# A change to a kernel

A Trainium2 kernel in raw Bass. Each change is traced through the code before it is run; then its result is given, and at the end why.

## The inputs

From the reference program:

~~~python
kernel_name = 'mk_conv_preact_d1_conv_nhwc768_9e1717'
_drawn_inputs = setup_inputs
def setup_inputs(seed: int = 0):
    np.random.seed(seed)
    _w = jnp.asarray
    def _rec_inputs():
        import jax
        import jax.numpy as jnp
        _gk = jax.random.key(seed)
        x = -0.0001538 + 1 * jax.random.normal(jax.random.fold_in(_gk, 1), (8, 32, 32, 768), jnp.float32)
        return x
    x = _rec_inputs()
    def _L0_conv_setup():
        import jax, jax.numpy as jnp
        import numpy as np
        B, Hs, Ws, DIM = (8, 32, 32, 768)
        NH, HD = (12, 64)
        def get_rel_pos(size, rel_pos):
            coords = jnp.arange(size)[:, None] - jnp.arange(size)[None, :] + (size - 1)
            return rel_pos[coords]
        key = jax.random.key(seed)
        ks = jax.random.split(key, 7)
        inv = 1.0 / np.sqrt(DIM)
        return {'x': jax.random.normal(ks[0], (B, Hs, Ws, DIM), jnp.float32), 'qkv_w': jax.random.normal(ks[1], (3 * DIM, DIM), jnp.float32) * inv, 'qkv_b': jax.random.normal(ks[2], (3 * DIM,), jnp.float32) * 0.02, 'proj_w': jax.random.normal(ks[3], (DIM, DIM), jnp.float32) * inv, 'proj_b': jax.random.normal(ks[4], (DIM,), jnp.float32) * 0.02, 'rel_pos_h': jax.random.normal(ks[5], (2 * Hs - 1, HD), jnp.float32) * 0.02, 'rel_pos_w': jax.random.normal(ks[6], (2 * Ws - 1, HD), jnp.float32) * 0.02}
    _L0_conv_all = _L0_conv_setup()
    _L0_conv_in = {k: v for k, v in _L0_conv_all.items() if k in ('qkv_w', 'qkv_b', 'proj_w', 'proj_b', 'rel_pos_h', 'rel_pos_w', )}
    del _L0_conv_all
    return {
        "x": x,
        "L0_conv_qkv_w": _L0_conv_in["qkv_w"],
        "L0_conv_qkv_b": _L0_conv_in["qkv_b"],
        "L0_conv_proj_w": _L0_conv_in["proj_w"],
        "L0_conv_proj_b": _L0_conv_in["proj_b"],
        "L0_conv_rel_pos_h": _L0_conv_in["rel_pos_h"],
        "L0_conv_rel_pos_w": _L0_conv_in["rel_pos_w"],
    }
def setup_inputs(seed=0):
    import zlib
    import numpy as np
    out = dict(_drawn_inputs(seed))
    spreads = {}
    factors = {'L0_conv_qkv_b': 2.739,
     'L0_conv_proj_b': 2.841,
     'L0_conv_rel_pos_h': 3.294,
     'L0_conv_rel_pos_w': 2.838}
    for name, (base, spread) in spreads.items():
        noise = np.random.default_rng([zlib.crc32(name.encode()), seed]).standard_normal(out[name].shape)
        drawn = base * np.exp(spread * noise) if base else spread * noise
        out[name] = jnp.asarray(drawn.astype(out[name].dtype))
    for name, factor in factors.items():
        out[name] = (out[name] * factor).astype(out[name].dtype)
    return out
~~~

## The kernel

This version passes the check below. Parts that the changes do not touch are left out, as marked.

~~~python
from contextlib import ExitStack
import numpy as np
import concourse.bass as bass
from concourse import mybir
F32 = mybir.dt.float32
F32R = mybir.dt.float32r
ACT = mybir.ActivationFunctionType
ALU = mybir.AluOpType
AX_X = mybir.AxisListType.X
P = 128
B, HS, WS, C = 8, 32, 32, 768
T = HS * WS
HALF = T // 2
NH, D = 12, 64
NPAIR = NH // 2
NIT = B * NPAIR
CB = C // P
KB = T // P
NREL = 2 * HS - 1
GROUP = C // 32
# ... lines 21 to 26 stand in the diff
    QK = 2 * CB
    VN = C // 2
    VG = 2 * (HALF // P)
    NG = QK + VG
    BANKS, SLOTS = 5, 4
    with ExitStack() as ctx:
        sb = lambda name, shape, dt: ctx.enter_context(nc.sbuf_tensor(name, shape, dt))
        sem = lambda name: ctx.enter_context(nc.semaphore(name))
# ... lines 35 to 52 left out
        ps = ctx.enter_context(nc.psum_tensor("ps_qkv", [P, BANKS, HALF], F32))
        ps_stat = ctx.enter_context(nc.psum_tensor("ps_stat", [P, HALF], F32))
        w_stage = x_raw[:, :, :].rearrange("p k t -> p (k t)")
        consts_in = sem("p1_consts_in")
# ... lines 57 to 66 left out
        qk_stored = [sem(f"qk_stored{i}") for i in range(SLOTS)]
        v_stored = [sem(f"v_stored{i}") for i in range(SLOTS)]
# ... lines 69 to 72 left out
        def _(sp):
# ... lines 74 to 83 left out
            def image(i, last):
                for h in range(2):
# ... lines 86 to 96 left out
                    for g in range(VG):
                        sp.wait_ge(v_out, VG + n * VG + g + 1)
# ... lines 99 to 105 stand in the diff
                sp.wait_ge(qk_stored[s], 32 * 2 * B * QK // SLOTS)
                sp.wait_ge(v_stored[s], 16 * 2 * B * VG // SLOTS)
        @block.scalar
        def _(act):
# ... lines 110 to 122 left out
            def image(i, last):
                split_hi(2 * i + 1, 1)
                for h in range(2):
                    n = 2 * i + h
                    if h == 1 and not last:
# ... lines 128 to 147 stand in the diff
        def _(dve):
            dve.wait_ge(consts_in, 32)
            nc.vector.tensor_scalar(bias[:, CB:QK], bias[:, CB:QK], SCALE, None, ALU.mult).then_inc(dve_step, 1)
# ... lines 151 to 177 left out
            def reciprocal_deviation(i):
                base = 1 + i * STEPS + 2 * CB + 3
                dve.wait_ge(gvar_ps, i + 1)
                nc.vector.tensor_scalar(gvar[:, :], ps_stat[:, 0:2], EPS, None, ALU.add).then_inc(var_ready, 1)
                dve.wait_ge(std_ready, i + 1)
# ... lines 183 to 189 stand in the diff
                dve.wait_ge(x_hi_done, n + 1)
                nc.vector.tensor_tensor(x_lo[:, h], xh, words(x_hi[:, h]), ALU.subtract).then_inc(x_lo_done, 1)
            def image(i, last):
                normalise(2 * i + 1, 1, i)
                for h in range(2):
                    n = 2 * i + h
                    if h == 1 and not last:
                        normalise(2 * i + 2, 0, i + 1)
                    for g in range(QK):
                        s = g % SLOTS
                        if h == 0 and g == 6 and not last:
                            statistics(i + 1)
                        if h == 0 and g == 11 and not last:
                            group_variance(i + 1)
                        dve.wait_ge(hi_out, n * QK + g + 1)
                        nc.vector.scalar_tensor_tensor(out_lo[:, s, :], ps[:, g % BANKS, :], bias[:, g:g + 1],
                                                       words(out_hi[:, s, :]), ALU.add, ALU.subtract).then_inc(lo_out, 1)
                    if h == 0 and not last:
                        reciprocal_deviation(i + 1)
            statistics(0)
# ... lines 210 to 216 stand in the diff
        def _(pe):
            def group_average(done, ready, col, i):
                pe.wait_ge(ready, i + 1)
                nc.tensor.matmul(ps_stat[:, 0:2], mean4[:, :], col, start=True, stop=True).then_inc(done, 1)
            def image(i, last):
                for h in range(2):
                    n = 2 * i + h
                    pe.wait_ge(x_lo_done, n + 1)
                    for g in range(NG):
# ... lines 226 to 249 left out
                        if h == 0 and not last and g == QK - 2:
                            group_average(gmean_ps, part_mean, moments[:, :], i + 1)
                        if h == 0 and not last and g == QK + 2:
                            group_average(gvar_ps, part_var, spread[:, 0:2], i + 1)
# ... lines 254 to 263 stand in the diff
    with ExitStack() as ctx:
        sb = lambda name, shape, dt: ctx.enter_context(nc.sbuf_tensor(name, shape, dt))
        pb = lambda name, shape: ctx.enter_context(nc.psum_tensor(name, shape, F32))
        sem = lambda name: ctx.enter_context(nc.semaphore(name))
        two = lambda name, shape, dt: [sb(f"{name}{i}", shape, dt) for i in range(2)]
        q_hi = two("q_hi", [P, 2, T], F32R)
        q_lo = two("q_lo", [P, 2, T], F32R)
        q_max = two("q_max", [P, 2, T], F32R)
        k_hi = two("k_hi", [P, 2, T], F32R)
        k_lo = two("k_lo", [P, 2, T], F32R)
        v = two("v", [P, KB, P], F32)
        qp_hi = sb("qp_hi", [P, T], F32R)
        qp_lo = sb("qp_lo", [P, T], F32R)
        rel_hi = sb("rel_hi", [P, 2, P], F32R)
        rel_lo = sb("rel_lo", [P, 2, P], F32R)
# ... lines 279 to 290 stand in the diff
        ps_o = pb("ps_o", [P, T])
        aux = pb("aux", [P, T])
        own = [slice(0, D), slice(D, P)]
# ... lines 294 to 315 stand in the diff
            for a, table in enumerate(rel_tables):
                for e in range(2):
                    sp.dma_start(offs[own[e], 0, a * P + e * D:a * P + e * D + NREL], table).then_inc(consts_in, 16)
# ... lines 319 to 321 left out
            def load_qp(n):
                sp.dma_start(words(qp_hi[:, :]), q_hi_d[n]).then_inc(qp_in, 16)
                sp.dma_start(words(qp_lo[:, :]), q_lo_d[n]).then_inc(qp_in, 16)
            def load_heads(n, s):
                for dst, src in ((q_hi, q_hi_d), (k_hi, k_hi_d), (q_lo, q_lo_d), (k_lo, k_lo_d)):
                    for e in range(2):
                        sp.dma_start(words(dst[s][own[e], e, :]), src[n][own[e], :]).then_inc(heads_in, 16)
                sp.dma_start(v[s][:, :, :], v_pairs[n]).then_inc(heads_in, 16)
            def store_offs(n):
                sp.wait_ge(offs_out, 4 * (n + 1))
                for a in range(2):
                    sp.dma_start(rel_scratch[a], offs[:, a, :]).then_inc(offs_stored, 16)
            def load_rel(n):
                sp.wait_ge(offs_stored, 32 * (n + 1))
                for a, rows in enumerate((h_rows, w_rows)):
                    for e in range(2):
                        src = bass.AP(rel_scratch.tensor, (a * P + e * D) * T, [[T, HS], [T + WS, HS], [1, WS]])
                        sp.dma_start(rel[rows[e], :].rearrange("p (a b) -> p a b", b=WS), src).then_inc(rel_in, 16)
            def load_max_rows(n, s):
                sp.wait_ge(max_t_done, n + 1)
# ... lines 342 to 404 stand in the diff
            act.wait_ge(consts_in, 16 * 7)
            nc.scalar.activation(rel_hi[:, :, :], offs[:, 0, 0:2 * P], ACT.Identity).then_inc(consts_out, 1)
# ... lines 407 to 512 stand in the diff
            def offsets(n):
                pe.wait_ge(qp_in, 32 * (n + 1))
# ... lines 515 to 521 stand in the diff
                        if a == 0:
                            moving = q[:, half * HALF:(half + 1) * HALF]
                        else:
                            moving = q[:, :].rearrange("p (h w) -> p w h", w=WS)[:, half * WS // 2:(half + 1) * WS // 2, :]
                        mm = nc.tensor.matmul(aux[:, half * HALF:(half + 1) * HALF], table[:, a, :], moving,
# ... lines 527 to 554 stand in the diff
                    for half in range(2):
                        cols = slice(half * HALF, (half + 1) * HALF)
                        mm = nc.tensor.matmul(ps_s[:, e, cols], k[s][:, e, keys], q[s][:, e, cols],
                                              start=(j == 0), stop=(j == 2))
# ... lines 559 to 565 stand in the diff
                                          start=(kb == 0), stop=(kb == KB - 1))
# ... lines 567 to 616 stand in the diff
            values(NIT - 1, 1, KB - 1, 1)
            denominators(NIT - 1)
def project_out(nc, x_t, o_pairs, w_t, v_bias_cols, bias_cols, out_t):
    with ExitStack() as ctx:
        sb = lambda name, shape, dt: ctx.enter_context(nc.sbuf_tensor(name, shape, dt))
        sem = lambda name: ctx.enter_context(nc.semaphore(name))
# ... lines 623 to 632 left out
        ps = ctx.enter_context(nc.psum_tensor("ps_y", [P, CB, HALF], F32))
# ... lines 634 to 638 left out
        y_stored = [sem(f"y_stored{i}") for i in range(CB)]
        block = ctx.enter_context(nc.Block())
        @block.sync
        def _(sp):
# ... lines 643 to 651 left out
            def image(i, last):
                for h in range(2):
                    n = 2 * i + h
                    for g in range(CB):
                        sp.wait_ge(y_done, n * CB + g + 1)
                        sp.dma_start(out_t[i, g * P:(g + 1) * P, h * HALF:(h + 1) * HALF], y[:, g, :]).then_inc(y_stored[g], 16)
# ... lines 658 to 664 stand in the diff
                sp.wait_ge(y_stored[g], 16 * 2 * B)
        @block.scalar
# ... lines 667 to 683 left out
        def _(dve):
# ... lines 685 to 687 left out
            def split_lo(n, h):
                for k in range(CB):
                    dve.wait_ge(o_hi_done, n * CB + k + 1)
                    op = nc.vector.scalar_tensor_tensor(o_lo[:, h, k, :], o_raw[:, h, k, :], v_bias[:, k:k + 1],
                                                        words(o_hi[:, h, k, :]), ALU.add, ALU.subtract)
                op.then_inc(o_lo_done, 1)
            def finish(i, n, h):
                for g in range(CB):
# ... lines 696 to 710 stand in the diff
        def _(pe):
            pe.wait_ge(w_lo_done, 1)
            def image(i, first):
                for h in range(2):
                    n = 2 * i + h
                    pe.wait_ge(o_lo_done, n + 1)
                    for g in range(CB):
                        if not (first and h == 0):
                            pe.wait_ge(y_done, (n - 1) * CB + g + 1)
                        cols = slice(g * P, (g + 1) * P)
                        for k in range(CB):
                            for j, (w, o) in enumerate(((w_hi, o_hi), (w_hi, o_lo), (w_lo, o_hi))):
                                mm = nc.tensor.matmul(ps[:, g, :], w[:, k, cols], o[:, h, k, :],
                                                      start=(k == 0 and j == 0), stop=(k == CB - 1 and j == 2))
                        mm.then_inc(block_done, 1)
            image(0, True)
            with pe.Fori(1, B) as i:
                image(i, False)
def build(nc, io):
    scratch = lambda name, shape: nc.dram_tensor(name, shape, F32, kind="Internal").ap()
    qk_hi = [scratch(f"{n}_hi_d", (NIT, P, T)) for n in "qk"]
# ... lines 732 to 743 stand in the diff
    q = np.arange(P) // PER_GROUP
    token = np.arange(T)
    j = np.arange(HS)[:, None]
# ... lines 747 to 751 left out
def kernel(x, L0_conv_qkv_w, L0_conv_qkv_b, L0_conv_proj_w, L0_conv_proj_b, L0_conv_rel_pos_h, L0_conv_rel_pos_w):
    import concourse.bacc as bacc
    from concourse.bass_utils import run_bass_kernel_spmd
    cols = lambda v: np.ascontiguousarray(np.asarray(v).reshape(-1, P).T)
# ... lines 756 to 768 left out
    io = {n: nc.dram_tensor(n, a.shape, F32, kind="ExternalInput").ap() for n, a in arrays.items()}
    io["out_t"] = nc.dram_tensor("out_t", (B, C, T), F32, kind="ExternalOutput").ap()
# ... lines 771 to 774 left out
~~~

## The check

Each version is built for the chip and then run in the instruction-level simulator with its race detector on. The run must end, and the outputs must be finite and agree with the reference within bounds. A version can fail by a data race, a semaphore race, a deadlock, NaN or inf, wrong values, a read of memory that it has not written, or a refusal by the build. The simulator fills memory that was never written with NaN and refuses most reads of bytes that still belong to an earlier tile.

## Change 1, to the kernel above

~~~diff
--- before.py
+++ after.py
@@ -21,6 +21,8 @@
 PER_GROUP = GROUP // CB
 EPS = 1e-5
 SCALE = float(D) ** -0.5
+def positive(value):
+    return not isinstance(value, int) or value > 0
 def words(ap):
     return ap.bitcast(F32)
 def project_qkv(nc, x_t, w_t, bias_cols, group_mean, qk_hi, qk_lo, v_rows):
@@ -99,7 +101,8 @@
                         kb, c = h * (HALF // P) + g // 2, g % 2
                         dst = v_rows[i, c * (NPAIR // 2):(c + 1) * (NPAIR // 2), :, kb, :].rearrange("j p d -> p j d")
                         sp.dma_start(dst, out_v[:, g % SLOTS, :].rearrange("p (j d) -> p j d", d=P)).then_inc(v_stored[g % SLOTS], 16)
-            with sp.Fori(0, B - 1) as i:
+            image(0, False)
+            with sp.Fori(1, B - 1) as i:
                 image(i, False)
             image(B - 1, True)
             for s in range(SLOTS):
@@ -128,20 +131,23 @@
                         split_hi(2 * i + 2, 0)
                     for g in range(QK):
                         s = g % SLOTS
-                        act.wait_ge(qk_stored[s], 32 * (n * (QK // SLOTS) + g // SLOTS))
+                        if positive(32 * (n * (QK // SLOTS) + g // SLOTS)):
+                            act.wait_ge(qk_stored[s], 32 * (n * (QK // SLOTS) + g // SLOTS))
                         act.wait_ge(group_done, n * NG + g + 1)
                         nc.scalar.activation(out_hi[:, s, :], ps[:, g % BANKS, :], ACT.Identity,
                                              bias=bias[:, g:g + 1]).then_inc(hi_out, 1)
                     for g in range(VG):
                         if g == 5 and h == 0 and not last:
                             deviation(i + 1)
-                        act.wait_ge(v_stored[g % SLOTS], 16 * (n * (VG // SLOTS) + g // SLOTS))
+                        if positive(16 * (n * (VG // SLOTS) + g // SLOTS)):
+                            act.wait_ge(v_stored[g % SLOTS], 16 * (n * (VG // SLOTS) + g // SLOTS))
                         act.wait_ge(group_done, n * NG + QK + g + 1)
                         nc.scalar.activation(out_v[:, g % SLOTS, :], ps[:, (QK + g) % BANKS, 0:VN],
                                              ACT.Identity).then_inc(v_out, 1)
             deviation(0)
             split_hi(0, 0)
-            with act.Fori(0, B - 1) as i:
+            image(0, False)
+            with act.Fori(1, B - 1) as i:
                 image(i, False)
             image(B - 1, True)
         @block.vector
@@ -183,7 +189,7 @@
                 nc.vector.reciprocal(rstd[:, :], std[:, :]).then_inc(dve_step, 3)
             def normalise(n, h, i):
                 dve.wait_ge(dve_step, 1 + (i + 1) * STEPS)
-                if not (isinstance(n, int) and n == 0):
+                if positive((n - 1) * NG):
                     dve.wait_ge(group_done, (n - 1) * NG)
                 xh = x_raw[:, :, h * HALF:(h + 1) * HALF]
                 nc.vector.tensor_scalar(xh, xh, gmean[:, 0:1], rstd[:, 1:2], ALU.subtract, ALU.mult).then_inc(x_normed, 1)
@@ -210,7 +216,8 @@
             group_variance(0)
             reciprocal_deviation(0)
             normalise(0, 0, 0)
-            with dve.Fori(0, B - 1) as i:
+            image(0, False)
+            with dve.Fori(1, B - 1) as i:
                 image(i, False)
             image(B - 1, True)
         @block.tensor
@@ -254,10 +261,11 @@
             pe.wait_ge(consts_in, 32)
             group_average(gmean_ps, part_mean, moments[:, :], 0)
             group_average(gvar_ps, part_var, spread[:, 0:2], 0)
-            with pe.Fori(0, B - 1) as i:
+            image(0, False)
+            with pe.Fori(1, B - 1) as i:
                 image(i, False)
             image(B - 1, True)
-def attend(nc, qk_hi, qk_lo, v_pairs, rel_tables, one_hots, identity, rel_scratch, o_pairs):
+def attend(nc, qk_hi, qk_lo, v_pairs, rel_tables, one_hots, identity, rel_scratch, den_scratch, rec_scratch, o_pairs):
     q_hi_d, k_hi_d = qk_hi
     q_lo_d, k_lo_d = qk_lo
     SLOTS = 4
@@ -279,12 +287,16 @@
         offs = sb("offs", [P, 2, T], F32)
         rel = sb("rel", [P, T], F32)
         prob = sb("prob", [P, 2, SLOTS, T], F32)
-        psum_p = sb("psum_p", [P, 2, T], F32)
+        prob_sum = sb("prob_sum", [P, 2, T], F32)
         raw = sb("raw", [P, T], F32)
+        den = sb("den", [P, T], F32)
+        den_cols = sb("den_cols", [P, 2 * T // P], F32)
+        rec_cols = sb("rec_cols", [P, 2 * T // P], F32)
         rec = sb("rec", [P, T], F32)
         o = sb("o", [P, T], F32)
         ones = sb("ones", [P, D], F32)
         ident = sb("ident", [P, P], F32)
+        half_max = sb("half_max", [P, 4 * KB], F32)
         mx = sb("mx", [P, P], F32)
         mx_t = sb("mx_t", [2 * KB, P], F32R)
         ps_s = pb("ps_s", [P, 2, T])
@@ -294,22 +306,35 @@
         h_rows = [slice(D, D + HS), slice(0, HS)]
         w_rows = [slice(D + HS, P), slice(HS, D)]
         max_row = [slice(D, D + 1), slice(0, 1)]
-        consts_in, consts_out, memsets, dve_consts = sem("consts_in"), sem("consts_out"), sem("memsets"), sem("dve_consts")
+        consts_in, consts_out, memsets, table_lo = sem("consts_in"), sem("consts_out"), sem("memsets"), sem("table_lo")
         qp_in, heads_in, offs_stored, rel_in, max_rows_in, o_stored = (
             sem(n) for n in ("qp_in", "heads_in", "offs_stored", "rel_in", "max_rows_in", "o_stored"))
+        den_stored, den_in, rec_stored, rec_in = (sem(n) for n in ("den_stored", "den_in", "rec_stored", "rec_in"))
         offs_done, offs_out = sem("offs_done"), sem("offs_out")
         q_copied, rel_hi_done, rel_lo_done = sem("q_copied"), sem("rel_hi_done"), sem("rel_lo_done")
-        tile_done, max_done, max_t_ps, max_t_done = sem("tile_done"), sem("max_done"), sem("max_t_ps"), sem("max_t_done")
+        tile_done, max_done, max_ready, max_t_ps, max_t_done = (
+            sem(n) for n in ("tile_done", "max_done", "max_ready", "max_t_ps", "max_t_done"))
         s_done, exp_done, pv_done = sem("s_done"), sem("exp_done"), sem("pv_done")
-        sum0, sum1 = sem("sum0"), sem("sum1")
-        den_done, rec_done, raw_out, o_done = sem("den_done"), sem("rec_done"), sem("raw_out"), sem("o_done")
+        sums = [sem("sum0"), sem("sum1")]
+        den_done, den_out, rec_small, raw_out, o_done = (
+            sem(n) for n in ("den_done", "den_out", "rec_small", "raw_out", "o_done"))
         block = ctx.enter_context(nc.Block())
+        SCORES = 2 * KB
+        TILES = 2 * 2 * KB
+        PER_STEP = (0, 0, 5, 5, 5, 5, 6, 6)
+        FIRST_TILE = [sum(PER_STEP[:kb]) for kb in range(KB)]
+        MEMSETS = 7
+        CONSTS_OUT = 9
         def pairs(engine, pair):
-            pair(0, 0, True, False)
-            with engine.Fori(0, NIT // 2 - 1) as j:
-                pair(2 * j + 1, 1, False, False)
-                pair(2 * j + 2, 0, False, False)
-            pair(NIT - 1, 1, False, True)
+            for n in range(3):
+                pair(n, n % 2)
+            with engine.Fori(1, NIT // 2 - 2) as j:
+                pair(2 * j + 1, 1)
+                pair(2 * j + 2, 0)
+            for n in range(NIT - 3, NIT):
+                pair(n, n % 2)
+        def before(n, end):
+            return not isinstance(n, int) or n < end
         @block.sync
         def _(sp):
             sp.wait_ge(memsets, 1)
@@ -342,63 +367,76 @@
                 for e in range(2):
                     dst = words(q_max[s][max_row[e], e, :]).rearrange("p (a b) -> p a b", b=P)
                     sp.dma_start(dst, words(mx_t[e * KB:(e + 1) * KB, :])).then_inc(max_rows_in, 16)
+            def reshape_denominators(n):
+                sp.wait_ge(den_out, n + 1)
+                sp.dma_start(den_scratch, den[0:P:D, :]).then_inc(den_stored, 16)
+                sp.wait_ge(den_stored, 16 * (n + 1))
+                sp.dma_start(den_cols[:, :], den_scratch.rearrange("e (p j) -> (e p) j", j=2 * T // P)).then_inc(den_in, 16)
+                sp.wait_ge(rec_small, n + 1)
+                sp.dma_start(rec_scratch.rearrange("e (p j) -> (e p) j", j=2 * T // P), rec_cols[:, :]).then_inc(rec_stored, 16)
+                if positive(n):
+                    sp.wait_ge(o_done, n)
+                sp.wait_ge(rec_stored, 16 * (n + 1))
+                for e in range(2):
+                    src = bass.AP(rec_scratch.tensor, e * T, [[0, D], [1, T]])
+                    sp.dma_start(rec[own[e], :], src).then_inc(rec_in, 16)
+            def store_o(n):
+                sp.wait_ge(o_done, n + 1)
+                sp.dma_start(o_pairs[n], o[:, :]).then_inc(o_stored, 16)
             load_qp(0)
-            sp.wait_ge(memsets, 7)
+            sp.wait_ge(memsets, MEMSETS)
             load_heads(0, 0)
             store_offs(0)
-            sp.wait_ge(offs_done, 4)
             load_qp(1)
-            sp.wait_ge(consts_out, 9)
+            sp.wait_ge(consts_out, CONSTS_OUT)
             load_rel(0)
+            sp.wait_ge(rel_in, 64)
+            store_offs(1)
+            load_qp(2)
+            sp.wait_ge(rel_lo_done, 4)
+            load_rel(1)
             load_max_rows(0, 0)
-            def pair(n, s, first, last):
-                if not last:
-                    store_offs(n + 1)
-                    if not first:
+            def pair(n, s):
+                if before(n, NIT - 2):
+                    store_offs(n + 2)
+                if before(n, NIT - 1):
+                    if positive(KB * n):
                         sp.wait_ge(pv_done, KB * n)
                     load_heads(n + 1, 1 - s)
-                    load_rel(n + 1)
-                if not first:
-                    sp.wait_ge(o_done, n)
-                    sp.dma_start(o_pairs[n - 1], o[:, :]).then_inc(o_stored, 16)
-                if not last:
+                if before(n, NIT - 2):
+                    sp.wait_ge(rel_lo_done, 4 * (n + 2))
+                if before(n, NIT - 3):
+                    load_qp(n + 3)
+                if before(n, NIT - 2):
+                    load_rel(n + 2)
+                if positive(n):
+                    reshape_denominators(n - 1)
+                    store_o(n - 1)
+                if before(n, NIT - 1):
                     load_max_rows(n + 1, 1 - s)
-            pair(0, 0, True, False)
-            sp.wait_ge(offs_done, 8)
-            load_qp(2)
-            with sp.Fori(0, NIT // 2 - 2) as j:
-                pair(2 * j + 1, 1, False, False)
-                sp.wait_ge(offs_done, 4 * (2 * j + 3))
-                load_qp(2 * j + 3)
-                pair(2 * j + 2, 0, False, False)
-                sp.wait_ge(offs_done, 4 * (2 * j + 4))
-                load_qp(2 * j + 4)
-            pair(NIT - 3, 1, False, False)
-            sp.wait_ge(offs_done, 4 * (NIT - 1))
-            load_qp(NIT - 1)
-            pair(NIT - 2, 0, False, False)
-            pair(NIT - 1, 1, False, True)
-            sp.wait_ge(o_done, NIT)
-            sp.dma_start(o_pairs[NIT - 1], o[:, :]).then_inc(o_stored, 16)
+            pairs(sp, pair)
+            reshape_denominators(NIT - 1)
+            store_o(NIT - 1)
             sp.wait_ge(o_stored, 16 * NIT)
         @block.gpsimd
         def _(pool):
             nc.gpsimd.memset(offs[:, 0, 0:2 * P], 0.0).then_inc(memsets, 1)
             nc.gpsimd.memset(ones[:, :], 1.0).then_inc(memsets, 1)
             for s in range(2):
+                nc.gpsimd.memset(words(k_lo[s][:, :, :]), 0.0).then_inc(memsets, 1)
                 nc.gpsimd.memset(words(q_max[s][:, :, :]), 0.0).then_inc(memsets, 1)
-                nc.gpsimd.memset(words(k_lo[s][:, :, :]), 0.0).then_inc(memsets, 1)
             nc.gpsimd.memset(mx[:, :], 0.0).then_inc(memsets, 1)
-            def pair(n, s, first, last):
+            def pair(n, s):
                 for kb in range(1, KB):
-                    pool.wait_ge(exp_done, 2 * KB * n + 2 * kb + 1)
+                    pool.wait_ge(exp_done, SCORES * n + 2 * kb + 1)
                     if kb == 1:
-                        if not first:
+                        if positive(n):
                             pool.wait_ge(den_done, n)
-                        nc.gpsimd.tensor_tensor(psum_p[:, 0, :], prob[:, 0, 0, :], prob[:, 0, 1, :], ALU.add).then_inc(sum0, 1)
+                        nc.gpsimd.tensor_tensor(prob_sum[:, 0, :], prob[:, 0, 0, :], prob[:, 0, 1, :], ALU.add).then_inc(sums[0], 1)
                     else:
-                        pool.wait_ge(sum0, (KB - 1) * n + kb - 1)
-                        nc.gpsimd.tensor_tensor(psum_p[:, 0, :], psum_p[:, 0, :], prob[:, 0, kb % SLOTS, :], ALU.add).then_inc(sum0, 1)
+                        pool.wait_ge(sums[0], (KB - 1) * n + kb - 1)
+                        nc.gpsimd.tensor_tensor(prob_sum[:, 0, :], prob_sum[:, 0, :], prob[:, 0, kb % SLOTS, :],
+                                                ALU.add).then_inc(sums[0], 1)
             pairs(pool, pair)
         @block.scalar
         def _(act):
@@ -407,106 +445,139 @@
             for s in range(2):
                 for e in range(2):
                     nc.scalar.activation(k_hi[s][own[1 - e], e, :], rel[own[1 - e], :], ACT.Identity).then_inc(consts_out, 1)
-            act.wait_ge(memsets, 7)
+            act.wait_ge(memsets, MEMSETS)
             for s in range(2):
                 for e in range(2):
                     nc.scalar.activation(k_lo[s][max_row[e], e, :], rel[max_row[e], :], ACT.Identity,
                                          scale=0.0, bias=1.0).then_inc(consts_out, 1)
-            act.wait_ge(dve_consts, 1)
+            act.wait_ge(table_lo, 1)
             def copy_offs(n):
                 for c in range(4):
                     act.wait_ge(offs_done, 4 * n + c + 1)
-                    if c == 0:
+                    if c == 0 and positive(n):
                         act.wait_ge(offs_stored, 32 * n)
                     nc.scalar.activation(offs[:, c // 2, (c % 2) * HALF:(c % 2 + 1) * HALF],
                                          aux[:, (c % 2) * HALF:(c % 2 + 1) * HALF], ACT.Identity).then_inc(offs_out, 1)
-            def rel_high(n, s):
+            def rel_high(n, s, e):
+                if e == 0:
+                    act.wait_ge(rel_in, 64 * (n + 1))
+                nc.scalar.activation(q_hi[s][h_rows[e], e, :], rel[h_rows[e], :], ACT.Identity).then_inc(rel_hi_done, 1)
+                nc.scalar.activation(q_hi[s][w_rows[e], e, :].rearrange("p (h w) -> p h w", w=WS),
+                                     rel[w_rows[e], :].rearrange("p (w h) -> p h w", h=HS), ACT.Identity).then_inc(rel_hi_done, 1)
+            def copy_q(n, s):
                 act.wait_ge(heads_in, 16 * 9 * (n + 1))
                 for e in range(2):
                     nc.scalar.activation(q_max[s][own[e], e, :], words(q_hi[s][own[e], e, :]), ACT.Identity).then_inc(q_copied, 1)
-                act.wait_ge(rel_in, 64 * (n + 1))
-                for e in range(2):
-                    nc.scalar.activation(q_hi[s][h_rows[e], e, :], rel[h_rows[e], :], ACT.Identity).then_inc(rel_hi_done, 1)
-                    nc.scalar.activation(q_hi[s][w_rows[e], e, :].rearrange("p (h w) -> p h w", w=WS),
-                                         rel[w_rows[e], :].rearrange("p (w h) -> p h w", h=HS), ACT.Identity).then_inc(rel_hi_done, 1)
+            def copy_output(n):
+                act.wait_ge(pv_done, KB * (n + 1))
+                if positive(n):
+                    act.wait_ge(o_done, n)
+                nc.scalar.activation(raw[:, :], ps_o[:, :], ACT.Identity).then_inc(raw_out, 1)
+            def copy_denominators(n):
+                act.wait_ge(den_done, n + 1)
+                if positive(n):
+                    act.wait_ge(den_stored, 16 * n)
+                nc.scalar.activation(den[:, :], aux[:, :], ACT.Identity).then_inc(den_out, 1)
             copy_offs(0)
-            rel_high(0, 0)
-            def pair(n, s, first, last):
-                if not last:
-                    copy_offs(n + 1)
+            copy_offs(1)
+            rel_high(0, 0, 0)
+            rel_high(0, 0, 1)
+            copy_q(0, 0)
+            def pair(n, s):
+                if before(n, NIT - 2):
+                    copy_offs(n + 2)
                 for kb in range(KB):
                     for e in range(2):
-                        act.wait_ge(s_done, 2 * KB * n + 2 * kb + e + 1)
-                        if kb >= SLOTS:
+                        act.wait_ge(s_done, SCORES * n + 2 * kb + e + 1)
+                        if positive(KB * n + kb - SLOTS + 1):
                             act.wait_ge(pv_done, KB * n + kb - SLOTS + 1)
-                            act.wait_ge(sum1 if e else sum0, (KB - 1) * n + max(kb - SLOTS, 1))
-                        elif not first:
-                            act.wait_ge(pv_done, KB * n + kb - SLOTS + 1)
-                            act.wait_ge(sum1 if e else sum0, (KB - 1) * n + kb - SLOTS + 1)
+                            summed = max(kb - SLOTS, 1) if kb >= SLOTS else kb - SLOTS + 1
+                            act.wait_ge(sums[e], (KB - 1) * n + summed)
                         nc.scalar.activation(prob[:, e, kb % SLOTS, :], ps_s[:, e, :], ACT.Exp).then_inc(exp_done, 1)
-                    if kb == 0 and not first:
-                        act.wait_ge(pv_done, KB * n)
-                        act.wait_ge(o_done, n - 1)
-                        nc.scalar.activation(raw[:, :], ps_o[:, :], ACT.Identity).then_inc(raw_out, 1)
-                    if kb == 3 and not last:
-                        rel_high(n + 1, 1 - s)
+                    if kb < 2 and before(n, NIT - 1):
+                        rel_high(n + 1, 1 - s, kb)
+                    if kb == 0 and positive(n):
+                        copy_output(n - 1)
+                    if kb == 1 and positive(n):
+                        copy_denominators(n - 1)
+                    if kb == 2 and before(n, NIT - 1):
+                        copy_q(n + 1, 1 - s)
             pairs(act, pair)
-            act.wait_ge(pv_done, KB * NIT)
-            act.wait_ge(o_done, NIT - 1)
-            nc.scalar.activation(raw[:, :], ps_o[:, :], ACT.Identity).then_inc(raw_out, 1)
+            copy_output(NIT - 1)
+            copy_denominators(NIT - 1)
         @block.vector
         def _(dve):
             dve.wait_ge(consts_out, 1)
             nc.vector.tensor_tensor(rel_lo[:, :, :].rearrange("p a b -> p (a b)"), offs[:, 0, 0:2 * P],
-                                    words(rel_hi[:, :, :]).rearrange("p a b -> p (a b)"), ALU.subtract).then_inc(dve_consts, 1)
-            dve.wait_ge(memsets, 7)
-            def rel_low(n, s):
-                dve.wait_ge(rel_hi_done, 4 * (n + 1))
-                for e in range(2):
-                    nc.vector.tensor_tensor(q_lo[s][h_rows[e], e, :], rel[h_rows[e], :], words(q_hi[s][h_rows[e], e, :]),
-                                            ALU.subtract).then_inc(rel_lo_done, 1)
-                    q_lo_w, q_hi_w = (x[s][w_rows[e], e, :].rearrange("p (h w) -> p h w", w=WS) for x in (q_lo, q_hi))
-                    nc.vector.tensor_tensor(q_lo_w, rel[w_rows[e], :].rearrange("p (w h) -> p h w", h=HS), words(q_hi_w),
-                                            ALU.subtract).then_inc(rel_lo_done, 1)
+                                    words(rel_hi[:, :, :]).rearrange("p a b -> p (a b)"), ALU.subtract).then_inc(table_lo, 1)
+            dve.wait_ge(memsets, MEMSETS)
+            def rel_low(n, s, e):
+                dve.wait_ge(rel_hi_done, 4 * n + 2 * e + 2)
+                nc.vector.tensor_tensor(q_lo[s][h_rows[e], e, :], rel[h_rows[e], :], words(q_hi[s][h_rows[e], e, :]),
+                                        ALU.subtract).then_inc(rel_lo_done, 1)
+                q_lo_w, q_hi_w = (x[s][w_rows[e], e, :].rearrange("p (h w) -> p h w", w=WS) for x in (q_lo, q_hi))
+                nc.vector.tensor_tensor(q_lo_w, rel[w_rows[e], :].rearrange("p (w h) -> p h w", h=HS), words(q_hi_w),
+                                        ALU.subtract).then_inc(rel_lo_done, 1)
             def row_max(n, t):
-                dve.wait_ge(tile_done, 2 * KB * n + t + 1)
-                if t == 0:
+                dve.wait_ge(tile_done, TILES * n + t + 1)
+                if t == 0 and positive(n):
+                    dve.wait_ge(max_ready, n)
+                nc.vector.reduce_max(half_max[:, t:t + 1], aux[:, (t % 2) * HALF:(t % 2 + 1) * HALF], AX_X).then_inc(max_done, 1)
+            def negate_max(n):
+                dve.wait_ge(max_done, TILES * (n + 1))
+                if positive(n):
                     dve.wait_ge(max_t_ps, n)
-                nc.vector.reduce_max(mx[:, t:t + 1], aux[:, :], AX_X).then_inc(max_done, 1)
-            def negate_max(n):
+                nc.vector.reduce_max(mx[:, 0:2 * KB], half_max[:, :].rearrange("p (t h) -> p t h", h=2), AX_X).then_inc(max_ready, 1)
                 dve.wait_ge(max_t_ps, n + 1)
-                dve.wait_ge(max_rows_in, 32 * n)
+                if positive(n):
+                    dve.wait_ge(max_rows_in, 32 * n)
                 nc.vector.tensor_scalar(mx_t[:, :], aux[0:2 * KB, 0:P], -1.0, None, ALU.mult).then_inc(max_t_done, 1)
+            def add(n, kb):
+                dve.wait_ge(exp_done, SCORES * n + 2 * kb + 2)
+                if kb == 1:
+                    if positive(n):
+                        dve.wait_ge(den_done, n)
+                    nc.vector.tensor_tensor(prob_sum[:, 1, :], prob[:, 1, 0, :], prob[:, 1, 1, :], ALU.add).then_inc(sums[1], 1)
+                else:
+                    dve.wait_ge(sums[1], (KB - 1) * n + kb - 1)
+                    nc.vector.tensor_tensor(prob_sum[:, 1, :], prob_sum[:, 1, :], prob[:, 1, kb % SLOTS, :],
+                                            ALU.add).then_inc(sums[1], 1)
+            def invert_denominators(n):
+                dve.wait_ge(den_in, 16 * (n + 1))
+                if positive(n):
+                    dve.wait_ge(rec_stored, 16 * n)
+                nc.vector.reciprocal(rec_cols[:, :], den_cols[:, :]).then_inc(rec_small, 1)
             def normalise(n):
-                dve.wait_ge(den_done, n + 1)
-                nc.vector.reciprocal(rec[:, :], aux[:, :]).then_inc(rec_done, 1)
-                dve.wait_ge(rec_done, n + 1)
+                dve.wait_ge(rec_in, 32 * (n + 1))
                 dve.wait_ge(raw_out, n + 1)
-                dve.wait_ge(o_stored, 16 * n)
+                if positive(n):
+                    dve.wait_ge(o_stored, 16 * n)
                 nc.vector.tensor_tensor(o[:, :], raw[:, :], rec[:, :], ALU.mult).then_inc(o_done, 1)
-            rel_low(0, 0)
-            for t in range(2 * KB):
+            rel_low(0, 0, 0)
+            rel_low(0, 0, 1)
+            for t in range(TILES):
                 row_max(0, t)
             negate_max(0)
-            def pair(n, s, first, last):
+            def pair(n, s):
                 for kb in range(KB):
-                    if kb == 1 and not first:
+                    if kb >= 2:
+                        add(n, kb - 1)
+                    elif kb == 0 and positive(n):
+                        add(n - 1, KB - 1)
+                    if kb < 2 and before(n, NIT - 1):
+                        rel_low(n + 1, 1 - s, kb)
+                    if before(n, NIT - 1):
+                        for t in range(FIRST_TILE[kb], FIRST_TILE[kb] + PER_STEP[kb]):
+                            row_max(n + 1, t)
+                    if kb == 3 and positive(n):
+                        invert_denominators(n - 1)
+                    if kb == 6 and positive(n):
                         normalise(n - 1)
-                    if kb >= 1:
-                        dve.wait_ge(exp_done, 2 * KB * n + 2 * kb + 2)
-                    if kb == 1:
-                        nc.vector.tensor_tensor(psum_p[:, 1, :], prob[:, 1, 0, :], prob[:, 1, 1, :], ALU.add).then_inc(sum1, 1)
-                    elif kb > 1:
-                        dve.wait_ge(sum1, (KB - 1) * n + kb - 1)
-                        nc.vector.tensor_tensor(psum_p[:, 1, :], psum_p[:, 1, :], prob[:, 1, kb % SLOTS, :], ALU.add).then_inc(sum1, 1)
-                    if not last and kb == 3:
-                        rel_low(n + 1, 1 - s)
-                    if not last and kb >= 4:
-                        for t in range(4 * (kb - 4), 4 * (kb - 3)):
-                            row_max(n + 1, t)
-                if not last:
+                if before(n, NIT - 1):
                     negate_max(n + 1)
             pairs(dve, pair)
+            add(NIT - 1, KB - 1)
+            invert_denominators(NIT - 1)
             normalise(NIT - 1)
         @block.tensor
         def _(pe):
@@ -515,7 +586,10 @@
                 for c in range(4):
                     a, half = c // 2, c % 2
                     if c < 2:
-                        pe.wait_ge(max_t_done, n)
+                        if positive(n - 1):
+                            pe.wait_ge(max_t_done, n - 1)
+                        elif isinstance(n, int) and n == 1:
+                            pe.wait_ge(offs_out, 4)
                     else:
                         pe.wait_ge(offs_out, 4 * n + c - 1)
                     for j, (table, q) in enumerate(((rel_hi, qp_hi), (rel_hi, qp_lo), (rel_lo, qp_hi))):
@@ -527,28 +601,31 @@
                                               start=(j == 0), stop=(j == 2))
                     mm.then_inc(offs_done, 1)
             def max_tile(n, s, t):
-                e, qb = t // KB, t % KB
+                e, qb, half = t // (2 * KB), t // 2 % KB, t % 2
                 if t == 0:
-                    pe.wait_ge(offs_out, 4 * (n + 1))
-                    pe.wait_ge(rel_lo_done, 4 * (n + 1))
+                    if before(n, NIT - 1):
+                        pe.wait_ge(offs_out, 4 * (n + 2))
+                    if positive(n - 1):
+                        pe.wait_ge(den_out, n - 1)
                     pe.wait_ge(heads_in, 16 * 9 * (n + 1))
-                else:
-                    pe.wait_ge(max_done, 2 * KB * n + t)
-                for half in range(2):
-                    mm = nc.tensor.matmul(aux[:, half * HALF:(half + 1) * HALF], q_hi[s][:, e, qb * P:(qb + 1) * P],
-                                          k_hi[s][:, e, half * HALF:(half + 1) * HALF], start=True, stop=True)
+                if t >= 2:
+                    pe.wait_ge(max_done, TILES * n + t - 1)
+                if t % (2 * KB) == 0:
+                    pe.wait_ge(rel_hi_done, 4 * n + 2 * e + 2)
+                mm = nc.tensor.matmul(aux[:, half * HALF:(half + 1) * HALF], q_hi[s][:, e, qb * P:(qb + 1) * P],
+                                      k_hi[s][:, e, half * HALF:(half + 1) * HALF], start=True, stop=True)
                 mm.then_inc(tile_done, 1)
             def transpose_max(n):
-                pe.wait_ge(max_done, 2 * KB * (n + 1))
+                pe.wait_ge(max_ready, n + 1)
                 nc.tensor.transpose(aux[:, 0:P], mx[:, :], ident[:, :]).then_inc(max_t_ps, 1)
-            def scores(n, s, e, kb, first):
+            def scores(n, s, e, kb):
                 keys = slice(kb * P, (kb + 1) * P)
                 if kb == 0 and e == 0:
                     pe.wait_ge(heads_in, 16 * 9 * (n + 1))
                     pe.wait_ge(rel_lo_done, 4 * (n + 1))
                     pe.wait_ge(q_copied, 2 * (n + 1))
-                if not (first and kb == 0):
-                    pe.wait_ge(exp_done, 2 * KB * n + 2 * (kb - 1) + e + 1)
+                if positive(SCORES * n + 2 * (kb - 1) + e + 1):
+                    pe.wait_ge(exp_done, SCORES * n + 2 * (kb - 1) + e + 1)
                 for j, (k, q) in enumerate(((k_hi, q_hi), (k_hi, q_lo), (k_lo, q_max))):
                     if j == 2 and kb == 0 and e == 0:
                         pe.wait_ge(max_rows_in, 32 * (n + 1))
@@ -559,7 +636,7 @@
                 mm.then_inc(s_done, 1)
             def values(n, s, kb, half):
                 if half == 0:
-                    pe.wait_ge(exp_done, 2 * KB * n + 2 * kb + 2)
+                    pe.wait_ge(exp_done, SCORES * n + 2 * kb + 2)
                 for e in range(2):
                     cols = slice(half * HALF, (half + 1) * HALF)
                     mm = nc.tensor.matmul(ps_o[own[e], cols], v[s][:, kb, own[e]], prob[:, e, kb % SLOTS, cols],
@@ -567,50 +644,50 @@
                 if half == 1:
                     mm.then_inc(pv_done, 1)
             def denominators(n):
-                pe.wait_ge(sum0, (KB - 1) * (n + 1))
-                pe.wait_ge(sum1, (KB - 1) * (n + 1))
+                if before(n, NIT - 3):
+                    pe.wait_ge(offs_out, 4 * (n + 4))
+                if before(n, NIT - 1):
+                    pe.wait_ge(max_t_done, n + 2)
+                for e in range(2):
+                    pe.wait_ge(sums[e], (KB - 1) * (n + 1))
                 for half in range(2):
                     for e in range(2):
                         cols = slice(half * HALF, (half + 1) * HALF)
-                        mm = nc.tensor.matmul(aux[own[e], cols], ones[:, :], psum_p[:, e, cols], start=True, stop=True)
+                        mm = nc.tensor.matmul(aux[own[e], cols], ones[:, :], prob_sum[:, e, cols], start=True, stop=True)
                 mm.then_inc(den_done, 1)
-            pe.wait_ge(memsets, 7)
-            pe.wait_ge(consts_out, 9)
-            pe.wait_ge(dve_consts, 1)
+            pe.wait_ge(memsets, MEMSETS)
+            pe.wait_ge(consts_out, CONSTS_OUT)
+            pe.wait_ge(table_lo, 1)
             offsets(0)
-            for t in range(2 * KB):
+            offsets(1)
+            for t in range(TILES):
                 max_tile(0, 0, t)
             transpose_max(0)
-            def pair(n, s, first, last):
-                if not last:
-                    offsets(n + 1)
+            def pair(n, s):
+                if before(n, NIT - 2):
+                    offsets(n + 2)
                 for kb in range(KB):
-                    tiles = [] if last or kb < 4 else list(range(4 * (kb - 4), 4 * (kb - 3)))
-                    scores(n, s, 0, kb, first)
-                    if tiles:
-                        max_tile(n + 1, 1 - s, tiles[0])
-                    scores(n, s, 1, kb, first)
-                    if tiles:
-                        max_tile(n + 1, 1 - s, tiles[1])
-                    if kb == 0:
-                        if not first:
-                            values(n - 1, 1 - s, KB - 1, 0)
-                            values(n - 1, 1 - s, KB - 1, 1)
-                    else:
-                        if kb == 1 and not first:
-                            if not last:
-                                pe.wait_ge(offs_out, 4 * (n + 2))
-                            denominators(n - 1)
-                            pe.wait_ge(raw_out, n)
-                        values(n, s, kb - 1, 0)
+                    t, tiles = FIRST_TILE[kb], PER_STEP[kb] if before(n, NIT - 1) else 0
+                    scores(n, s, 0, kb)
+                    for i in range(tiles - tiles // 3 - 2):
+                        max_tile(n + 1, 1 - s, t + i)
+                    t += max(tiles - tiles // 3 - 2, 0)
+                    scores(n, s, 1, kb)
+                    for i in range(tiles // 3):
+                        max_tile(n + 1, 1 - s, t + i)
+                    t += tiles // 3
+                    if kb == 1 and positive(n):
+                        denominators(n - 1)
+                        pe.wait_ge(raw_out, n)
+                    if kb >= 1 or positive(n):
+                        m, ms, mkb = (n, s, kb - 1) if kb else (n - 1, 1 - s, KB - 1)
+                        values(m, ms, mkb, 0)
                         if tiles:
-                            max_tile(n + 1, 1 - s, tiles[2])
-                        values(n, s, kb - 1, 1)
+                            max_tile(n + 1, 1 - s, t)
+                        values(m, ms, mkb, 1)
                         if tiles:
-                            max_tile(n + 1, 1 - s, tiles[3])
-                    if kb == 3 and not first and not last:
-                        pe.wait_ge(rec_done, n)
-                if not last:
+                            max_tile(n + 1, 1 - s, t + 1)
+                if before(n, NIT - 1):
                     transpose_max(n + 1)
             pairs(pe, pair)
             values(NIT - 1, 1, KB - 1, 0)
@@ -658,7 +735,8 @@
                     if not last:
                         sp.wait_ge(o_lo_done, n + 1)
                         load(i + 1, h)
-            with sp.Fori(0, B - 1) as i:
+            image(0, False)
+            with sp.Fori(1, B - 1) as i:
                 image(i, False)
             image(B - 1, True)
             for g in range(CB):
@@ -696,15 +774,19 @@
                     dve.wait_ge(block_done, n * CB + g + 1)
                     if g == 0:
                         dve.wait_ge(x_in[h], 16 * (i + 1))
-                    dve.wait_ge(y_stored[g], 16 * n)
+                    if positive(16 * n):
+                        dve.wait_ge(y_stored[g], 16 * n)
                     nc.vector.scalar_tensor_tensor(y[:, g, :], ps[:, g, :], bias[:, g:g + 1], x_res[:, h, g, :],
                                                    ALU.add, ALU.add).then_inc(y_done, 1)
             split_lo(0, 0)
             split_lo(1, 1)
-            with dve.Fori(0, B - 1) as i:
+            def image(i):
                 for h in range(2):
                     finish(i, 2 * i + h, h)
                     split_lo(2 * i + h + 2, h)
+            image(0)
+            with dve.Fori(1, B - 1) as i:
+                image(i)
             for h in range(2):
                 finish(B - 1, 2 * (B - 1) + h, h)
         @block.tensor
@@ -732,12 +814,14 @@
     qk_lo = [scratch(f"{n}_lo_d", (NIT, P, T)) for n in "qk"]
     v_d = scratch("v_d", (NIT, P, KB, P))
     rel_scratch = scratch("rel_d", (2, P, T))
+    den_scratch, rec_scratch = scratch("den_d", (2, T)), scratch("rec_d", (2, T))
     o_d = scratch("o_d", (NIT, P, T))
     by_image = lambda ap: ap.rearrange("(i j) p t -> i (j p) t", j=NPAIR)
     project_qkv(nc, io["x_t"], io["qkv_w_t"], io["qk_bias"], io["group_mean"],
                 [by_image(a) for a in qk_hi], [by_image(a) for a in qk_lo],
                 v_d.rearrange("(i j) p k d -> i j p k d", j=NPAIR))
-    attend(nc, qk_hi, qk_lo, v_d, (io["rel_h_t"], io["rel_w_t"]), io["one_hots"], io["identity"], rel_scratch, o_d)
+    attend(nc, qk_hi, qk_lo, v_d, (io["rel_h_t"], io["rel_w_t"]), io["one_hots"], io["identity"], rel_scratch,
+           den_scratch, rec_scratch, o_d)
     project_out(nc, io["x_t"], o_d.rearrange("(i j) p t -> i j p t", j=NPAIR), io["proj_w_t"], io["v_bias"],
                 io["proj_bias"], io["out_t"])
 def shape_constants():
~~~

### Trace

1. Hunks in order.
 - `positive`: new helper. It drops a wait whose value is a plain int of 0 or less.
 - project_qkv: image 0 is peeled on SP, ACT, DVE and PE. Waits on `qk_stored` and `v_stored` become conditional; the condition on the `group_done` wait in `normalise` changes.
 - attend, buffers: `psum_p` becomes `prob_sum`; `den`, `den_cols`, `rec_cols`, `half_max`, two DRAM scratches and new semaphores are added.
 - `pairs`: three pairs peeled at each end.
 - SP: offsets run two pairs ahead; denominators go through DRAM.
 - Pool: renames, memset order.
 - ACT: `rel_high` per head, `copy_q`, `copy_output`, `copy_denominators`.
 - DVE: half-tile maxima, `invert_denominators`, shifted adds.
 - PE: 32 half tiles in `aux`, a new schedule, new waits in `offsets` and `denominators`.
 - project_out: image 0 peeled. build: scratches passed.

2. Peeling. `positive` returns True for a loop value, so only literal trips lose waits, and those waits were for 0 or below. `normalise(1, 1, 0)` has `(n - 1) * NG` = 0 and needs none. Project loops run image 0, then 1..6, then 7. In attend NIT = 48: pairs 0,1,2, then j = 1..21 gives 3..44, then 45,46,47. Slot parity holds. Some waits of project_qkv are left out, so nothing is claimed there.

3. Space. Attend per partition: five doubled operands 80 KiB, v 8, qp 8, rel tables 2, offs 8, rel 4, prob 32, prob_sum 8, raw/den/rec/o 16, small ones about 2: 168 KiB, below the 208 usable. PSUM is unchanged at 4 + 2 + 2 banks.

4. Does `aux` keep readers and writers apart?
 - `offsets(n+2)` in pair n waits `max_t_done` ≥ n+1, after the read of transpose n. Its c = 2 and 3 wait `offs_out` 4(n+2)+1 and +2. `offsets(1)` has its literal `offs_out` 4.
 - `denominators(n-1)` in pair n waits `offs_out` 4(n+3), covering `offsets(n+2)`.
 - `max_tile(n+1, ..., 0)` waits `den_out` ≥ n. Tile t ≥ 2 waits `max_done` ≥ 32(n+1)+t-1, the reader of tile t-2 in the same bank.
 - The transpose waits `max_ready`, which follows all 32 reads.
 - The final `denominators(47)` overwrites what `copy_denominators(46)` read; `values(47, 1, 7, 0)` first waits for exp 16·47+16, issued after that copy on ACT, a strict FIFO engine.
 `aux` closes.

5. Tile counts. `PER_STEP` sums to 32. With 5 tiles PE issues 2, 1, 1, 1; with 6 it issues 2, 2, 1, 1; with 0, `range(-2)` is empty. `half_max` column t = e·16 + qb·2 + half, and the reduction over pairs yields column e·8+qb, as the transposed rows expect. `negate_max` waits `max_done` before reading `half_max`.

6. Prob slots. exp(n, kb) waits `pv_done` 8n+kb-3. For kb < 4 the last adder of the slot is number 7(n-1)+kb+4 = 7n+kb-3, which is the wait. For kb ≥ 4 it is 7n+max(kb-4, 1). At n = 0, kb = 3 the value is 0 and nothing used the slot. Closes.

7. Could the new chain stall? Pair n: PE at kb 1 does `denominators(n-1)`, needing DVE's `add(n-1, 7)` at kb 0 and Pool's last sum. ACT copies at kb 1, SP stores, DVE inverts at kb 3 and normalises at kb 6. SP before that needs `offs_out`, `pv_done` 8n (PE kb 0) and `rel_lo_done` 4(n+2) (DVE kb 1). None needs DVE kb 3. `load_max_rows(n+1)` needs the end of DVE's pair, and PE needs it only in pair n+1. No cycle.

8. Denominator bytes. `den[0:P:D, :]` takes partitions 0 and 64, each holding its head's sum, since `ones` has 64 equal columns. `den_scratch` is rewritten after `rec_small` n, which followed `den_in` 16n. `rec_scratch` is rewritten after `rec_small` n+1; DVE did `normalise(n-1)` with its `rec_in` 32n earlier. `rec` waits `o_done` n. Writers precede every reader.

9. Operand slots. `load_heads(n+1)` waits `pv_done` 8n, after scores of n-1. In pair 0 that is absent, but slot 1 is fresh and `load_max_rows(0, 0)` waited on `max_t_done`. `rel_high(n+1)` follows exp(n, 0), whose `s_done` comes after pair n-1's matmuls. `qp` reload follows `store_offs`, whose `offs_out` implies the matmuls finished. `rel` reload waits `rel_lo_done` 4(n+2). Closes.

10. `rel_scratch` is a single DRAM buffer, written by `sp.dma_start(rel_scratch[a], offs[:, a, :])` and read by `load_rel` through `bass.AP(rel_scratch.tensor, ...)`. Does each write wait for the previous read? In the prelude, `load_rel(0)`, then `sp.wait_ge(rel_in, 64)`, then `store_offs(1)`: yes. Next come `load_rel(1)`, `load_max_rows(0, 0)`, and in pair 0 `store_offs(2)`. That store waits only `offs_out` 12.

11. What does `offs_out` 12 imply? ACT issues `copy_offs(2)` first in pair 0, after `rel_high(0, ...)`, which waited `rel_in` 64. The wait for `rel_in` 128 is in `rel_high(1, ...)`, at kb 0 after that copy. PE's `offsets(2)` waits `qp_in` 96, whose load was issued before `load_rel(1)`, and `max_t_done` 1, which rests on `rel_hi_done` 4. SP's `max_t_done` 1 is the same chain. So nothing requires `rel_in` 128 before `store_offs(2)`.

12. Middle trip, n = 10: `load_rel(11)` is issued in pair 9; `store_offs(12)` waits `offs_out` 52, from `copy_offs(12)`. `rel_high(11)` with `rel_in` 768 comes later on ACT. SP's `rel_lo_done` 48, which would imply it, stands after `store_offs(12)`. Previously `store_offs(n+1)` followed `copy_offs(n+1)`, which came after `rel_high(n)` and its `rel_in`; running one pair further ahead removed that order.

13. Does the shared SP queue order it? The Trainium skill (DMA: Bandwidth & Descriptors) says a later descriptor's completion on one engine and queue shows an earlier one finished reading, but nothing orders DMAs across the 16 engines; the completion semaphore is the ordering. `load_rel` and `store_offs` have different shapes, so equal addresses need not be on equal engines. From pair 2 on, a `den_stored` wait lies between, but its two-partition source uses few engines. For pairs 0 and 1 not even that exists. The bytes overlap: the store writes the whole of `rel_scratch[a]`.

14. Weighing. `aux`, prob slots, the denominator round trip and progress all close. One fault remains: `store_offs(2)` writes `rel_scratch` in DRAM while no wait shows that `load_rel(1)` has finished reading, and every later pair repeats it. In time the read probably finishes long before, so values would stay right; an ordering check that covers DRAM should report the pair. The doubt is whether the checker takes same-queue DMAs as ordered. The forecast is a data race.

Verdict before the run: it fails with a data race (chance of passing: 36 in 100).

### Result

The version failed with a data race.

~~~text
RaceCondition: Single-core race (core 0)
WRITE(rel_d) without proper synchronization with prior op READ(rel_d) that updates rel_in to 80, but this WRITE only waited on rel_in >= 64. Both are SDMA packets (numbered per (queue, engine) ring, over the whole run, in the order their producers registered them): prior is packets on HWDGE queue of SP (qSPDynamicHW) engines 0,1,2,3,4,5,6,7,8,9,10,11,12,13,14,15 (#558 on engine 0); current is packets on HWDGE queue of SP (qSPDynamicHW) engines 0,1,2,3,4,5,6,7,8,9,10,11,12,13,14,15 (#564 on engine 0): the two DMAs spray these bytes over their engines differently (or the simulator does not know  [cut]
Prior Instruction I-3969 :  SP DMACopy wait:S[offs_stored]>=64 out=[dt.float32@rel_set+65536:[[1024, 32], [32, 32], [1, 32]]] in=[dt.float32@rel_d_set:[[1024, 32], [1056, 32], [1, 32]]] queue=qSPDynamicHW mode=Copy oob_is_err=True cce_op=AluOpType.bypass single_packet=False ant_dge_precooked=True  update:S[rel_in]+=16
Current Instruction I-3977 :  SP DMACopy wait:S[offs_out]>=12 out=[dt.float32@rel_d_set:[[1024, 128], [1, 1024]]] in=[dt.float32@offs_set:[[2048, 128], [1, 1024]]] queue=qSPDynamicHW mode=Copy oob_is_err=True cce_op=AluOpType.bypass single_packet=False ant_dge_precooked=True  update:S[offs_stored]+=16
~~~

## Trying a fix

Steps 10 to 13 already found this fault. The READ of `rel_d` is a `load_rel(1)` transfer raising `rel_in` to 80; the WRITE is `store_offs(2)`, waiting `offs_out` 12, with SP's last `rel_in` wait at 64. The message is cut while describing the engine spread. A repair can supply `rel_in` 64(n+2) before `store_offs(n + 2)`.

~~~diff
--- before.py
+++ after.py
@@ -399,4 +399,5 @@
             def pair(n, s):
                 if before(n, NIT - 2):
+                    sp.wait_ge(rel_in, 64 * (n + 2))
                     store_offs(n + 2)
                 if before(n, NIT - 1):
~~~

Before `store_offs(n + 2)`, SP has issued `load_rel(0)` to `load_rel(n + 1)`, four transfers of 16 each, so 64(n+2) is exactly reachable and needs only those DMAs to land. Pair 0 waits 128, pair 1 waits 192, pair 45 waits 3008. Later `rel_in` increments follow on SP, so no semaphore race or cycle appears. The remaining risk is a second fault hidden by the early stop, in the denominator round trip or the `aux` schedule; their recounted waits close. Chance of passing: 87 in 100.

The patched version passed the check.

The run confirms the repair: with `rel_in` at 64(n+2) before `store_offs(n + 2)`, the check passes and no second fault shows; the patched version was not run on a chip. The patch cures the fault and keeps offsets two pairs ahead. It gives up, in pairs 0 and 1 at least, the overlap of `load_rel(n + 1)` still reading with the stores and SP's later issues, `load_heads(n + 1)` among them. The prelude's 64 already guards `store_offs(1)`; no other place needs mending.

## Why change 1 failed

The deciding rule is in the Trainium skill on DMA: nothing orders DMAs across the 16 engines except completion semaphores. In the passing kernel `store_offs(n + 1)` depended on `copy_offs(n + 1)`, which ACT ran after `rel_high(n, ...)` had waited for `load_rel(n)`. A chip thus has no guarantee for the failing version either; actual corruption was not run.

The trace in hindsight. Steps 10 and 11 decided it.

Step 12's waits are read rightly, but step 14 overreaches. Its "every later pair repeats it" misses a wait: from `store_offs(4)` in pair 2 on, SP has passed `rec_small`, which follows `den_in` from a load of `den_cols` issued after the `load_rel` at risk. Step 13 names only `den_stored` and its "two-partition source". If the `den_cols` load is carried as 128 rows it uses 16 engines, and by the skill page its increments land after every earlier write of each engine. Only the stores in pairs 0 and 1 are then plainly bare; the patched version puts the direct wait before each.

Step 14's doubt about same-queue DMAs is settled: the checker does not take them as ordered here, where its message gives as the reason that the two DMAs spray the bytes over their engines differently, or that the simulator does not know; the rest is cut.

To carry over. When a store into a reused DRAM scratch is moved a step earlier in a software pipeline, check that something still orders it after the loads from that scratch have finished reading. A wait that implies their completion does so; sharing the issuing queue orders the write after the read only where the same engine carries both.
